# A change to a kernel

A Trainium2 kernel in raw Bass. Each change is traced through the code before it is run; then its result is given, and at the end why.

## The inputs

From the reference program:

~~~python
kernel_name = 'mk_conv_attn_hybrid_d4_conv_nchw96_d88e4c'
~~~

The reference program's inputs, by name, type and shape:

~~~text
x: float32 [4, 96, 64, 64]
L0_conv_kv_w: float32 [192, 96]
L0_conv_q_w: float32 [96, 96]
L0_conv_lepe_w: float32 [96, 1, 5, 5]
L0_conv_lepe_b: float32 [96]
L0_conv_proj_w: float32 [96, 96]
L0_conv_proj_b: float32 [96]
L1_conv_kernel: float32 [96, 96, 3, 3]
L2_attn_Wqkv: float32 [96, 288]
L2_attn_bqkv: float32 [288]
L2_attn_Wff: float32 [96, 96]
L2_attn_bff: float32 [96]
L2_ffn_W1: float32 [384, 96]
L2_ffn_b1: float32 [384]
L2_ffn_W2: float32 [96, 384]
L2_ffn_b2: float32 [96]
L3_attn_w1: float32 [192, 96]
L3_attn_bn1_gamma: float32 [192]
L3_attn_bn1_beta: float32 [192]
L3_attn_bn1_mean: float32 [192]
L3_attn_bn1_var: float32 [192]
L3_attn_r: float32 [192, 192]
L3_attn_i: float32 [192, 192]
L3_attn_rb: float32 [192]
L3_attn_ib: float32 [192]
L3_attn_w2: float32 [96, 192]
L3_attn_bn2_gamma: float32 [96]
L3_attn_bn2_beta: float32 [96]
L3_attn_bn2_mean: float32 [96]
L3_attn_bn2_var: float32 [96]
L3_ffn_W1: float32 [384, 96]
L3_ffn_b1: float32 [384]
L3_ffn_W2: float32 [96, 384]
L3_ffn_b2: float32 [96]
~~~

## The kernel

This version passes the check below. Parts that the changes do not touch are left out, as marked.

~~~python
from contextlib import ExitStack
import concourse.bass as bass
from concourse import mybir
F32 = mybir.dt.float32
F16 = mybir.dt.float16
F8 = mybir.dt.float8e5
ALU = mybir.AluOpType
ACT = mybir.ActivationFunctionType
AX = mybir.AxisListType
B, C, HW = 4, 96, 64
N = HW * HW
LOW = HW // 2
NQ = LOW * LOW
HEADS, HD = 3, 32
CH = 512
NCH = N // CH
# ... lines 17 to 23 stand in the diff
HT = HID // 128
H2 = 2 * C
R = 64
# ... lines 27 to 41 left out
class Phase:
    def __init__(self, nc, ctx, name, sems):
        self.nc = nc
        self.by_name = {s: ctx.enter_context(nc.semaphore(f"{name}_{s}")) for s in sems.split()}
# ... lines 46 to 58 stand in the diff
    raw1 = [m.arena[0:C, i * HID:(i + 1) * HID] for i in range(2)]
    raw2 = [m.arena[:, 2 * HID + i * HT * C:2 * HID + (i + 1) * HT * C] for i in range(2)]
    o = 4 * HID
    rawb = [m.arena[:, o + 4 * i:o + 4 * i + 4] for i in range(2)]
    bnv = m.arena[0:C + 1, o + 16:o + 16 + 4 * H2].rearrange("p (f c) -> p f c", f=4)
# ... lines 64 to 69 stand in the diff
        @block.sync
# ... lines 71 to 76 stand in the diff
            for ap, value in ((m.xn[C:C + 1, :], 1.0), (m.samp, 0.0), (m.dist, 0.0), (m.ones, 1.0), (m.eps, EPS)):
                link(pool.memset(ap, value))
        @block.vector
        def _(dve):
            link = Chain(dve, s["dve"])
            dve.wait_ge(s["loaded"], 16 * len(loads))
            for i in range(2):
                dve.tensor_scalar(m.w1q[:, i, :], raw1[i], 1.0, None, ALU.mult, saturate=False)
# ... lines 85 to 90 stand in the diff
            dve.sem_inc(s["var"], 1)
            dve.wait_ge(s["sqrt"], 2)
            link(dve.reciprocal(bnt, bnv[:, 3, :]))
            link(dve.tensor_tensor(bnt, bnt, bnv[:, 0, :], ALU.mult))
# ... lines 95 to 102 left out
        def _(act):
            act.wait_ge(s["var"], 1)
            act.activation(bnv[:, 3, :], bnv[:, 3, :], ACT.Sqrt).then_inc(s["sqrt"], 1)
# ... lines 106 to 121 stand in the diff
                link = Chain(g, s["pads"])
                for ap, value in pads:
                    link(g.memset(ap, value))
# ... lines 125 to 132 stand in the diff
                    link(ins)
            link(dve.bn_aggr(st[:, 0:2], st[:, 8:8 + 6 * NCH]))
            link(dve.tensor_tensor(st[:, 2:3], st[:, 0:1], st[:, 0:1], ALU.mult))
            link(dve.tensor_tensor(st[:, 1:2], st[:, 1:2], st[:, 2:3], ALU.add))
            dve.sem_inc(s["moments"], 1)
            dve.wait_ge(s["grouped"], 1)
            link(dve.tensor_copy(st[:, 0:2], m.ps[0:C, 0:2]))
            link(dve.tensor_tensor(st[:, 2:3], st[:, 0:1], st[:, 0:1], ALU.mult))
            link(dve.tensor_tensor(st[:, 3:4], st[:, 1:2], st[:, 2:3], ALU.subtract))
# ... lines 142 to 151 stand in the diff
                t2 = t.rearrange("p (a two b) -> p a two b", two=2, b=LOW)
                u = m.arena[0:C, N // 2:N // 2 + NQ].rearrange("p (a b) -> p a b", b=LOW)
                link(dve.tensor_tensor(u, t2[:, :, 0, :], t2[:, :, 1, :], ALU.add))
# ... lines 155 to 157 left out
        def _(pe):
            pe.wait_ge(s["moments"], 1)
            pe.matmul(m.ps[0:C, 0:2], m.gmean[:, :], st[:, 0:2], start=True, stop=True).then_inc(s["grouped"], 1)
        @block.scalar
        def _(act):
# ... lines 163 to 168 stand in the diff
    kq = [("k", h, j) for h in range(HEADS) for j in range(NCH)]
    kq += [("q", h, j) for h in range(HEADS) for j in range(NQ // CH)]
    groups = kq + [("v", 0, j) for j in range(NCH)] + [("t", 0, j) for j in range(NT // 4)]
    samp = m.samp[:, :].rearrange("p (a b) -> p a b", b=SPW)
    def bank(g, p0=0, p1=C, w=CH):
        return m.ps[p0:p1, (g % 8) * CH:(g % 8) * CH + w]
    with nc.Block() as block:
        @block.tensor
        def _(pe):
            for g, (kind, h, j) in enumerate(groups):
                if g >= 8:
                    if g - 8 < len(kq):
                        pe.wait_ge(s["rest"], g - 8 + 1)
                    else:
                        pe.wait_ge(s["high"], g - 8 + 1)
                if kind == "k":
                    ins = pe.matmul(bank(g), m.wk[:, h, :], m.xn[0:C, j * CH:(j + 1) * CH], start=True, stop=True)
                elif kind == "q":
                    rows = CH // LOW
# ... lines 188 to 196 left out
                ins.then_inc(s["product"], 1)
        @block.scalar
        def _(act):
            vp = m.vp.rearrange("p (a b) -> p a b", b=VPW)
            for g, (kind, h, j) in enumerate(groups):
                if kind == "t":
                    continue
                act.wait_ge(s["product"], g + 1)
                if kind == "k":
                    ins = act.activation(m.ks[0:C, h, j * CH:(j + 1) * CH], bank(g), ACT.Copy)
                elif kind == "q":
                    ins = act.activation(m.qs[0:C, h, j * CH:(j + 1) * CH], bank(g), ACT.Copy, scale=scale)
                else:
                    ins = act.activation(vp[:, 2 + RPC * j:2 + RPC * (j + 1), 2:2 + HW],
                                         bank(g).rearrange("p (a b) -> p a b", b=HW), ACT.Copy)
                ins.then_inc(s["high"], 1)
        @block.vector
        def _(dve):
            for g, (kind, h, j) in enumerate(groups):
                if kind == "k":
                    dve.wait_ge(s["high"], g + 1)
                    a = m.ks[64:96, h, j * CH:(j + 1) * CH]
                    dve.tensor_tensor(a, bank(g, 64, 96), a, ALU.subtract).then_inc(s["rest"], 1)
                elif kind == "q":
                    dve.wait_ge(s["high"], g + 1)
                    a = m.qs[32:64, h, j * CH:(j + 1) * CH]
                    dve.scalar_tensor_tensor(out=a, in0=bank(g, 32, 64), scalar=scale, in1=a,
                                             op0=ALU.mult, op1=ALU.subtract).then_inc(s["rest"], 1)
                elif kind == "t":
                    dve.wait_ge(s["product"], g + 1)
                    dve.tensor_copy(m.vt[:, 4 * j:4 * j + 4, :],
                                    bank(g, 0, 128, 4 * C).rearrange("p (a b) -> p a b", b=C)).then_inc(s["rest"], 1)
    ph.clear()
def attention_phase(nc, m, ph):
    s = ph.by_name
    TT = HEADS * NT
# ... lines 233 to 236 left out
    OWN = 3
# ... lines 238 to 244 left out
    def read(eng, k):
        if by_dve(k):
            eng.wait_ge(s["reduced"], dve_has(k))
        else:
            eng.wait_ge(s["copied"], k + 1 - dve_has(k))
    def slot(T):
        return m.ps[:, (T % 2) * 2 * CH:(T % 2 + 1) * 2 * CH]
    def acc(c, g):
        return m.ps[32 * g:32 * g + 32, (4 + c) * CH:(5 + c) * CH]
# ... lines 254 to 256 left out
    def rows_of(tap, slab):
        dy, dx = tap // 5, tap % 5
        return (vp[:, dy + SLAB * slab:dy + SLAB * (slab + 1), dx:dx + HW],
                lepe[:, SLAB * slab:SLAB * (slab + 1), :])
    with nc.Block() as block:
        @block.tensor
        def _(pe):
            def max_product(k):
                h, i = k // NM, k % NM
                if k >= NM:
                    read(pe, k - 2)
                elif k >= 8:
                    read(pe, k - 8)
# ... lines 270 to 287 stand in the diff
                h, t = T // NT, T % NT
                if T >= 2:
                    pe.wait_ge(s["exped"], T - 1)
# ... lines 291 to 297 left out
                for c in range(2):
                    ins = pe.matmul(slot(T)[:, c * CH:(c + 1) * CH], m.ks[0:C + 1, h, t * 128:(t + 1) * 128],
                                    m.qs[0:C + 1, h, c * CH:(c + 1) * CH], start=True, stop=True)
                ins.then_inc(s["scored"], 1)
# ... lines 302 to 310 stand in the diff
                if by_dve(k):
                    return
                M = k // NCH
                i = k % NCH - dve_has(k % NCH)
# ... lines 315 to 317 left out
                act.activation(m.mx[:, M % 2, i, :], mbank(k), ACT.Copy).then_inc(s["copied"], 1)
            for k in range(NM):
                copy_chunk(k)
            for T in range(TT):
                h, t = T // NT, T % NT
                if t == 0:
                    act.wait_ge(s["row_mm"], h + 1)
                    act.activation(m.qs[C:C + 1, h, :], slot(T)[0:1, :], ACT.Copy).then_inc(s["row"], 1)
                act.wait_ge(s["scored"], T + 1)
                if T >= 4:
                    act.wait_ge(s["weighed"], (T - 4) // 2 + 1)
                act.activation(m.e[:, T % 4, :], slot(T), ACT.Exp).then_inc(s["exped"], 1)
# ... lines 330 to 333 left out
        def _(dve):
            link = Chain(dve, s["dve"])
            done = [0]
            def filter_piece():
                p = done[0]
                done[0] += 1
                tap, slab = p // OWN, p % OWN
                src, dst = rows_of(tap, slab)
# ... lines 342 to 344 left out
                else:
                    dve.wait_ge(s["filtered"], p - OWN + 1)
                    dve.scalar_tensor_tensor(out=dst, in0=src, scalar=m.lepew[:, tap:tap + 1], in1=dst,
                                             op0=ALU.mult, op1=ALU.add).then_inc(s["filtered"], 1)
# ... lines 349 to 354 left out
            def fold(M):
                n = NCH - dve_has(NCH - 1)
                v = m.mx[:, M % 2, :, :]
                dve.wait_ge(s["copied"], (M + 1) * n)
# ... lines 359 to 377 left out
            for h in range(HEADS):
                for t in range(NT):
                    if h + 1 < HEADS:
                        max_step((h + 1) * NM + 2 * t)
                        while done[0] < first * (h * NT + t + 1) // ((HEADS - 1) * NT):
                            filter_piece()
# ... lines 384 to 390 stand in the diff
                    fold((h + 2) * MT - 1)
                    close_max(h + 1)
            dve.wait_ge(s["weighed"], TT // 2)
            dve.tensor_copy(m.avs[HEADS - 1], m.ps[:, 4 * CH:6 * CH]).then_inc(s["summed"], 1)
            dve.wait_ge(s["filtered"], TAPS * OWN)
        @block.gpsimd
        def _(pool):
            link = Chain(pool, s["pool"])
            tmp = m.dist.rearrange("p (a b) -> p a b", b=SPW)[:, 1:1 + LOW, 1:1 + LOW]\
                   .rearrange("p (a two) b -> p a two b", two=2)
            def halves(ap):
                return ap.rearrange("p a (two b) -> p a two b", two=2)
            for tap in range(TAPS):
                src, dst = rows_of(tap, OWN)
                src, dst = halves(src), halves(dst)
                weight = m.lepew[:, tap:tap + 1].rearrange("p (a b c) -> p a b c", a=1, b=1)\
                          .broadcast_to([C, SLAB, 2, LOW])
                link(pool.tensor_tensor(tmp, src, weight, ALU.mult))
                if tap == 0:
                    bias = m.lepeb[:, 0:1].rearrange("p (a b c) -> p a b c", a=1, b=1).broadcast_to([C, SLAB, 2, LOW])
                    link(pool.tensor_tensor(dst, tmp, bias, ALU.add))
                else:
                    link(pool.tensor_tensor(dst, dst, tmp, ALU.add))
    ph.clear()
def distribute_phase(nc, m, ph):
    s = ph.by_name
    G = LOW // 4
    dist = m.dist.rearrange("p (a b) -> p a b", b=SPW)
    scale = C ** -0.5
    logits = [m.tiles[:, i * CH:i * CH + 4 * WIN] for i in range(2)]
    probs = [m.tiles[:, (2 + i) * CH:(2 + i) * CH + 4 * WIN] for i in range(3)]
    turned = [m.tiles[0:WIN, (5 + i) * CH:(6 + i) * CH] for i in range(2)]
    windows = [m.vt_flat[0:WIN, 2 * CH + i * 4 * C:2 * CH + (i + 1) * 4 * C] for i in range(4)]
    def bank(b, p=128, w=CH):
        return m.ps[0:p, b * CH:b * CH + w]
# ... lines 426 to 429 left out
    with nc.Block() as block:
# ... lines 431 to 485 left out
        def _(dve):
            link = Chain(dve, s["dve"])
            def divide(c):
                rows = CH // LOW
# ... lines 490 to 495 left out
            def shift(g):
# ... lines 497 to 500 left out
                dve.tensor_tensor(t, rows4(bank(g % 2, 128, 4 * WIN), WIN),
                                  m.negmask.rearrange("p (a w) -> p a w", a=1).broadcast_to([128, 4, WIN]),
                                  ALU.add).then_inc(s["masked"], 1)
                dve.wait_ge(s["masked"], g + 1)
                link(dve.tensor_reduce(m.rowv[:, 0:4], t, AX.X, ALU.max))
                dve.tensor_tensor(t, t, spread(m.rowv[:, 0:4]), ALU.subtract).then_inc(s["shifted"], 1)
            def normalise(g):
# ... lines 508 to 511 left out
                dve.tensor_tensor(p, p, spread(m.rowv[:, 8:12]), ALU.mult).then_inc(s["probs"], 1)
            def add_out(g):
                dve.wait_ge(s["out"], g + 1)
                xc = m.x[:, g * CH:(g + 1) * CH]
                dve.scalar_tensor_tensor(out=xc, in0=bank(6 + g % 2, C), scalar=m.projb[:, 0:1], in1=xc,
                                         op0=ALU.add, op1=ALU.add).then_inc(s["added"], 1)
# ... lines 518 to 528 left out
        def _(act):
            for i in range(G + 3):
                if i < G:
                    act.wait_ge(s["shifted"], i + 1)
                    if i >= 3:
                        act.wait_ge(s["turned"], i - 2)
                    act.activation(probs[i % 3], logits[i % 2], ACT.Exp, scale=scale).then_inc(s["exped"], 1)
                if 0 <= i - 1 < G:
# ... lines 537 to 540 left out
                    act.activation(windows[g % 4], bank(2 + g % 2, WIN, 4 * C), ACT.Copy).then_inc(s["win_sb"], 1)
                if 0 <= i - 2 < G:
                    g = i - 2
                    act.wait_ge(s["turned"], g + 1)
                    if g >= 2:
                        act.wait_ge(s["out"], g - 1)
                    act.activation(turned[g % 2], bank(4 + g % 2, WIN), ACT.Copy).then_inc(s["probs_sb"], 1)
# ... lines 548 to 571 stand in the diff
    G = NCH
    CA = C + 1
    def bank(b, p=128, w=CH):
        return m.ps[0:p, b * CH:b * CH + w]
    def four(ap):
        return ap.rearrange("p (r c) -> p r c", r=4)
    def normed(g):
        return m.xtok[:, (g % 2) * 4 * CA:(g % 2 + 1) * 4 * CA]
    junk = m.arena[:, 0:4 * C]
    with nc.Block() as block:
        @block.tensor
        def _(pe):
            for g in range(G + 1):
                if g < G:
                    if g >= 3:
                        pe.wait_ge(s["normed"], g - 2)
# ... lines 588 to 591 left out
                    ins.then_inc(s["centred"], 1)
                if g >= 1:
                    q = g - 1
                    pe.wait_ge(s["normed"], q + 1)
                    if q >= 2:
                        pe.wait_ge(s["placed"], q - 1)
# ... lines 598 to 600 left out
                    ins.then_inc(s["turned"], 1)
                    if gram:
                        if q == 0:
                            pe.wait_ge(s["ones"], 1)
# ... lines 605 to 609 left out
        def _(act):
            for g in range(G):
                act.wait_ge(s["centred"], g + 1)
                for r in range(4):
                    ins = act.activation(junk[:, r * C:(r + 1) * C], bank(g % 3)[:, r * C:(r + 1) * C], ACT.Square,
                                         accum_out=m.dev[:, 4 * g + r:4 * g + r + 1])
                    ins.then_inc(s["squared"], 1)
                act.wait_ge(s["squared"], 4 * g + 4)
                act.activation(m.dev[:, NT + 4 * g:NT + 4 * g + 4], m.dev[:, 4 * g:4 * g + 4], ACT.Sqrt,
                               bias=m.eps[:, 0:1], scale=1.0 / C).then_inc(s["rooted"], 1)
        @block.vector
        def _(dve):
            def place(q):
                dve.wait_ge(s["turned"], q + 1)
                dve.tensor_copy(out[0:C, q * CH:(q + 1) * CH], bank(3 + q % 2, C))\
                   .then_inc(s["placed"], 1)
            if gram:
                dve.memset(m.xtok.rearrange("p (r c) -> p r c", c=CA)[:, :, C:CA], 1.0).then_inc(s["ones"], 1)
            for g in range(G):
# ... lines 629 to 634 left out
                dve.tensor_tensor(four(normed(g))[:, :, 0:C], four(bank(g % 3, 128, 4 * C)),
                                  inv.rearrange("p (r c) -> p r c", c=1).broadcast_to([128, 4, C]), ALU.mult)\
                   .then_inc(s["normed"], 1)
# ... lines 638 to 641 left out
def linear_attention_phase(nc, m, ph):
# ... lines 643 to 645 left out
    def bank(b, p=128, w=CH):
        return m.ps[0:p, b * CH:b * CH + w]
    with nc.Block() as block:
        @block.tensor
        def _(pe):
            gram, gk, kvt, m2, a = small
            pe.wait_ge(s["step"], 1)
            pe.matmul(bank(3, CA, C), gram, m.wkva[:, 0:C], start=True, stop=True).then_inc(s["small"], 1)
            pe.wait_ge(s["step"], 2)
            pe.matmul(bank(4, C, C), m.wkva[:, C:2 * C], gk[:, 0:C], start=True, stop=True).then_inc(s["small"], 1)
            pe.wait_ge(s["step"], 3)
            pe.matmul(bank(7, C, C), kvt[0:C, 0:C], m.wff[:, :], start=True, stop=True).then_inc(s["small"], 1)
            pe.wait_ge(s["step"], 4)
            pe.matmul(bank(6, CA, C), m.wqt[:, :], m2[0:C, 0:C], start=True, stop=True).then_inc(s["small"], 1)
            pe.wait_ge(s["step"], 5)
            for j in range(NCH):
                if j >= 2:
                    pe.wait_ge(s["added"], j - 1)
                pe.matmul(bank(j % 2, C), a[:, 0:C], m.xn[0:CA, j * CH:(j + 1) * CH], start=True, stop=True)\
                  .then_inc(s["out"], 1)
        @block.vector
        def _(dve):
            gram, gk, kvt, m2, a = small
            dve.tensor_copy(gram, bank(5, CA, CA)).then_inc(s["step"], 1)
            dve.wait_ge(s["small"], 1)
            dve.tensor_copy(gk[:, 0:C], bank(3, CA, C)).then_inc(s["step"], 1)
            dve.wait_ge(s["small"], 2)
            dve.tensor_tensor(kvt[0:C, 0:C], bank(4, C, C), m.bdmask[:, :], ALU.mult).then_inc(s["step"], 1)
            dve.wait_ge(s["small"], 3)
            dve.tensor_copy(m2[0:C, 0:C], bank(7, C, C)).then_inc(s["step"], 1)
            dve.wait_ge(s["small"], 4)
            dve.tensor_copy(a[:, 0:C], bank(6, CA, C)).then_inc(s["step"], 1)
            for j in range(NCH):
                dve.wait_ge(s["out"], j + 1)
                xc = m.x[:, j * CH:(j + 1) * CH]
# ... lines 681 to 687 stand in the diff
    CA = C + 1
    at = [0]
    def place_in_arena(words, dt=F32, p=128):
        a = at[0]
# ... lines 692 to 702 left out
    def bank(b, p=128, w=CH):
        return m.ps[0:p, b * CH:b * CH + w]
# ... lines 705 to 708 left out
    def turn_bank(g):
        return bank(2 + g % 2, C)
    up_banks = m.ps[:, 4 * CH:7 * CH]
# ... lines 712 to 717 stand in the diff
            for i in range(G + 3):
                if i < G:
                    if i >= 2:
                        pe.wait_ge(s["normed"], i - 1)
# ... lines 722 to 724 left out
                    ins.then_inc(s["centred"], 1)
                if 0 <= i - 1 < G:
                    g = i - 1
                    pe.wait_ge(s["normed"], g + 1)
                    if g >= 2:
                        pe.wait_ge(s["placed"], g - 1)
# ... lines 731 to 733 left out
                    ins.then_inc(s["turned"], 1)
                if 0 <= i - 2 < G:
                    g = i - 2
                    pe.wait_ge(s["placed"], g + 1)
                    if g >= 1:
                        pe.wait_ge(s["up"], g)
# ... lines 740 to 742 left out
                    ins.then_inc(s["up_mm"], 1)
                if 0 <= i - 3 < G:
                    g = i - 3
                    pe.wait_ge(s["hidden"], g + 1)
                    if g >= 1:
                        pe.wait_ge(s["down"], g)
# ... lines 749 to 751 left out
                    ins.then_inc(s["down_mm"], 1)
        @block.scalar
        def _(act):
            for i in range(G + 3):
                if i < G:
                    act.wait_ge(s["centred"], i + 1)
                    if i >= 2:
                        act.wait_ge(s["summed"], i - 1)
                    act.activation(sq[i % 2], centre_bank(i), ACT.Square).then_inc(s["squared"], 1)
# ... lines 761 to 770 left out
                if 0 <= i - 3 < G:
# ... lines 772 to 775 left out
                    act.activation(down16[g % 2], down_bank, ACT.Copy).then_inc(s["down"], 1)
        @block.vector
        def _(dve):
            for i in range(G + 3):
                if i < G:
                    dve.wait_ge(s["squared"], i + 1)
                    dve.tensor_reduce(m.dev[:, 4 * i:4 * i + 4], four(sq[i % 2]), AX.X, ALU.add).then_inc(s["summed"], 1)
                if 0 <= i - 1 < G:
                    g = i - 1
                    dve.wait_ge(s["turned"], g + 1)
                    if g >= 2:
                        dve.wait_ge(s["up_mm"], g - 1)
                    dve.tensor_scalar(in8[g % 2], turn_bank(g), 1.0, None, ALU.mult, saturate=False)\
                       .then_inc(s["placed"], 1)
                if i < G:
                    inv = m.dev[:, 2 * NT + 4 * i:2 * NT + 4 * i + 4]
                    dve.wait_ge(s["rooted"], i + 1)
                    dve.reciprocal(inv, m.dev[:, NT + 4 * i:NT + 4 * i + 4]).then_inc(s["inverted"], 1)
                    dve.wait_ge(s["inverted"], i + 1)
                    if i >= 2:
                        dve.wait_ge(s["turned"], i - 1)
                    dve.tensor_tensor(four(tok[i % 2]), four(centre_bank(i)),
                                      inv.rearrange("p (r c) -> p r c", c=1).broadcast_to([128, 4, C]), ALU.mult)\
                       .then_inc(s["normed"], 1)
                if 0 <= i - 2 < G:
                    g = i - 2
                    dve.wait_ge(s["up"], g + 1)
                    for t in range(HT):
                        dve.tensor_scalar(sum16[g % 2][:, t * CH:(t + 1) * CH], up16[g % 2][:, t * CH:(t + 1) * CH],
                                          m.bq[:, f, t:t + 1], None, ALU.add).then_inc(s["biased"], 1)
                    dve.wait_ge(s["biased"], HT * (g + 1))
                    if g >= 2:
                        dve.wait_ge(s["down_mm"], g - 1)
                    dve.tensor_scalar(hid8[g % 2], sum16[g % 2], 0.0, None, ALU.max, saturate=False)\
                       .then_inc(s["hidden"], 1)
                if 0 <= i - 3 < G:
                    g = i - 3
                    dve.wait_ge(s["down"], g + 1)
                    if g >= 2:
                        dve.wait_ge(s["added"], g - 1)
                    dve.tensor_scalar(out16[g % 2], down16[g % 2], m.bq[0:C, f, HT:HT + 1], None, ALU.add)\
                       .then_inc(s["down_biased"], 1)
        @block.gpsimd
        def _(pool):
# ... lines 820 to 825 stand in the diff
    CA = C + 1
    PB = R // 2
    hs, g1, g2 = m.a3[0], m.a3[1], m.a3[0]
    W = PB * H2
# ... lines 830 to 832 left out
    def bank(g, w=CH):
        return m.ps[:, (g % 8) * CH:(g % 8) * CH + w]
    with nc.Block() as block:
        @block.tensor
        def _(pe):
            for g in range(PB // 2):
                if g >= 8:
                    pe.wait_ge(s["hidden"], g - 7)
# ... lines 841 to 844 left out
            for j in range(NS):
                g = PB // 2 + j
                pe.wait_ge(s["hidden"], min(PB // 2, (j + 1) * CH // (2 * H2) + 1))
                if j < 8:
                    pe.wait_ge(s["hidden"], g - 7)
# ... lines 850 to 854 left out
        def _(act):
            for g in range(PB // 2):
                act.wait_ge(s["hid_mm"], g + 1)
                act.activation(hs[:, 2 * g * H2:2 * (g + 1) * H2], bank(g, 2 * H2), ACT.Relu).then_inc(s["hidden"], 1)
        @block.vector
        def _(dve):
            for j in range(NS):
                dve.wait_ge(s["dft_mm"], j + 1)
                dve.tensor_copy(g1[:, j * CH:(j + 1) * CH], bank(PB // 2 + j)).then_inc(s["staged"], 1)
        @block.sync
        def _(sp):
            z = d["spec1"].rearrange("ri (two q) k c -> ri two k q c", two=2)
            for part in range(SPLIT):
                q0, q1 = part * PB // SPLIT, (part + 1) * PB // SPLIT
                sp.wait_ge(s["staged"], NS * (part + 1) // SPLIT)
# ... lines 870 to 883 left out
def mix_phase(nc, m, ph):
# ... lines 885 to 894 left out
    def bank(b):
        return m.ps[:, b * CH:b * CH + W]
    def scale(eng, i, q, scaled, done):
        k0, k1 = PARTS[q]
        rows = R if k0 in (0, K1 - 1) else r2
        dst = (gr, gi)[i]
# ... lines 901 to 909 left out
    with nc.Block() as block:
        @block.gpsimd
        def _(g):
            for q in range(len(PARTS)):
                scale(g, 1, q, s["raw_i"], s["scaled_i"])
        @block.tensor
        def _(pe):
# ... lines 917 to 926 left out
            for p in range(PAIRS):
# ... lines 928 to 932 left out
                for i in range(n):
                    kk = k + i
                    rows = R if kk in (0, K1 - 1) else r2
# ... lines 936 to 994 left out
def inverse_phase(nc, m, d, ph):
    s = ph.by_name
    PB = R // 2
    g3, g4 = m.a3[1], m.a3[0]
    yc = m.yc[0:C, :].rearrange("p (f n) -> p f n", f=2)
    G = PB // 4
    def bank(g, p=C):
        return m.ps[0:p, (g % 8) * CH:(g % 8 + 1) * CH]
    with nc.Block() as block:
        @block.sync
        def _(sp):
            for ri in range(2):
                k0, k1 = ri, K1 - ri
                sp.dma_start(d["spec2"][ri, :, k0:k1, :].rearrange("n k c -> n (k c)"),
                             g3[ri * R:(ri + 1) * R, k0 * H2:k1 * H2]).then_inc(s["stored"], 16)
            sp.wait_ge(s["stored"], 32)
            z = d["spec2"].rearrange("ri (two q) k c -> ri two k q c", two=2)
            for part in range(2):
                q0, q1 = part * PB // 2, (part + 1) * PB // 2
                for par in range(2):
                    for ri, (lo, k0, k1) in enumerate(((0, 0, K1), (K1, 1, K1 - 1))):
                        p = par * R + lo
                        sp.dma_start(g4[p:p + k1 - k0, q0 * H2:q1 * H2].rearrange("k (q c) -> k q c", c=H2),
                                     z[ri, par, k0:k1, q0:q1, :]).then_inc(s["fetched0"] if part == 0 else s["fetched1"], 16)
# ... lines 1019 to 1040 left out
        def _(dve):
            for g in range(2 * G):
                b4, half = g // 2, g % 2
                dst = yc[:, half, :].rearrange("p (i q) -> p q i", q=PB)[:, 4 * b4:4 * b4 + 4, :]
                dve.wait_ge(s["dft_mm"], g + 1)
                dve.tensor_copy(dst, bank(g).rearrange("p (q i) -> p q i", q=4)).then_inc(s["tokens"], 1)
            for j in range(NCH):
                dve.wait_ge(s["shifted"], j + 1)
                xc = m.x[:, j * CH:(j + 1) * CH]
                t = m.work[0:C, (j % 2) * CH:(j % 2 + 1) * CH]
                dve.tensor_tensor(xc, xc, t, ALU.add).then_inc(s["added"], 1)
        @block.scalar
        def _(act):
            for j in range(NCH):
                act.wait_ge(s["out"], j + 1)
                if j >= 2:
                    act.wait_ge(s["added"], j - 1)
# ... lines 1058 to 1070 stand in the diff
            return ctx.enter_context(nc.sbuf_tensor(name, shape, dt))[tuple(slice(None) for _ in shape)]
        m = Memory()
        m.ps = ctx.enter_context(nc.psum_tensor("ps", [128, 8 * CH], F32))[:, :]
        m.x = sb("x_image", [C, N])
        m.xn = sb("x_normed", [C + 1, N])
        m.arena = sb("arena", [128, ARENA])
# ... lines 1077 to 1080 left out
        m.dist = sb("distribution", [C, SPW * SPW])
        m.f1 = sb("dft_first", [128, 128])
# ... lines 1083 to 1089 stand in the diff
        m.sel = sb("half_sums", [128, 64])
        m.bounds = sb("bounds", [128, 2])
        m.ones = sb("ones", [128, 32])
        m.eps = sb("eps", [128, 1])
        m.wk = sb("wk", [C, HEADS, C])
        m.wq = sb("wq", [C, HEADS, C])
        m.wv = sb("wv", [C, C])
        m.proj = sb("proj", [C, C])
# ... lines 1098 to 1104 stand in the diff
        m.bff = sb("bff", [C, 1])
        m.w1a = sb("w1a", [C + 1, H2])
        m.w2 = sb("w2", [C, 2, C])
# ... lines 1108 to 1114 left out
        m.stats = sb("stats", [C, 8 + 6 * NCH])
# ... lines 1116 to 1121 left out
        m.vt = m.arena[:, o:o + NT * C].rearrange("p (t c) -> p t c", c=C)
# ... lines 1123 to 1129 left out
        m.vp = m.arena[0:C, o:o + VPW * VPW]
        o += VPW * VPW
        m.work = m.arena[:, o:o + HEADS * NQ]
# ... lines 1133 to 1172 stand in the diff
            norm_ffn_phase(nc, m, p_ffn, 0)
            token_norm_phase(nc, m, p_ln, m.xn)
# ... lines 1175 to 1188 stand in the diff
    k1 = np.arange(K1)
    f1 = np.zeros((R, 2, 2, R))
    f2 = np.zeros((2, R, R, 2))
# ... lines 1192 to 1206 left out
    ct, st = cs.transpose(2, 1, 0), sn.transpose(2, 1, 0)
# ... lines 1208 to 1225 left out
def kernel(**inp):
# ... lines 1227 to 1230 left out
    arr = constants()
# ... lines 1232 to 1234 left out
    arr["wq"] = np.stack([np.concatenate([q[h].T] * 3, 1) for h in range(HEADS)], 1)
    arr["wv"] = kv[:, 1].reshape(C, C).T
    arr["proj"] = a["L0_conv_proj_w"].T
# ... lines 1238 to 1244 stand in the diff
    arr["wff"] = a["L2_attn_Wff"]
    arr["bff"] = a["L2_attn_bff"][:, None]
    arr["w1"] = a["L3_attn_w1"].T
    arr["w2"] = a["L3_attn_w2"].T.reshape(2, C, C).transpose(1, 0, 2)
    rows = lambda v: np.broadcast_to(v, (C + 1,) + v.shape)
# ... lines 1250 to 1254 left out
    for i, layer in enumerate(("L2_ffn", "L3_ffn")):
        arr[f"ffw1_{i}"] = a[f"{layer}_W1"].T
        arr[f"ffw2_{i}"] = a[f"{layer}_W2"].T.reshape(HT, 128, C).transpose(1, 0, 2).reshape(128, HT * C)
        b = np.zeros((128, 4), np.float32)
# ... lines 1259 to 1265 stand in the diff
         for k, v in arr.items()}
    for k in ("ffw1", "ffw2", "ffb"):
        t[k] = [t.pop(f"{k}_{i}") for i in range(2)]
# ... lines 1269 to 1275 left out
~~~

## The check

Each version is built for the chip and then run in the instruction-level simulator with its race detector on. The run must end, and the outputs must be finite and agree with the reference within bounds. A version can fail by a data race, a semaphore race, a deadlock, NaN or inf, wrong values, a read of memory that it has not written, or a refusal by the build. The simulator fills memory that was never written with NaN and refuses most reads of bytes that still belong to an earlier tile.

## Change 1, to the kernel above

~~~diff
--- before.py
+++ after.py
@@ -17,7 +17,10 @@
 NT = N // 128
 RPC = CH // HW
 VPW = HW + 4
-XPW = HW + 2
+XPR = HW + 2
+XPW = HW + 4
+THIRD = C // 3
+XS, WS = 64.0, 64.0
 SPW = LOW + 2
 WIN = 3 * SPW
 HID = 4 * C
@@ -46,13 +49,18 @@
     def clear(self):
         for s in self.by_name.values():
             self.nc.sync.sem_clear(s)
-def setup_phase(nc, m, d, ph):
+PIECES = 4
+PW = N // PIECES
+def load_image(sp, m, src, p_load):
+    for j in range(PIECES):
+        sp.dma_start(m.x[:, j * PW:(j + 1) * PW], src[:, j * PW:(j + 1) * PW]).then_inc(p_load.by_name["loaded"], 16)
+def setup_phase(nc, m, d, ph, image0, p_load):
     s = ph.by_name
-    loads = [(m.gmean, d["gmean"]), (m.avg, d["avg"]), (m.center, d["center"]), (m.ident, d["ident"]),
+    loads = [(m.gmean, d["gmean"]), (m.center, d["center"]), (m.ident, d["ident"]),
              (m.f1, d["f1"]), (m.f2, d["f2"]), (m.tf, d["tf"]), (m.ui, d["ui"]), (m.negmask, d["negmask"]),
              (m.bdmask, d["bdmask"]), (m.sel, d["sel"]), (m.bounds, d["bounds"]),
              (m.wk, d["wk"]), (m.wq, d["wq"]), (m.wv, d["wv"]), (m.proj, d["proj"]), (m.projb, d["projb"]),
-             (m.lepew, d["lepew"]), (m.lepeb, d["lepeb"]), (m.conv, d["conv"]),
+             (m.lepew, d["lepew"]), (m.lepeb, d["lepeb"]),
              (m.wkva, d["wkva"]), (m.wqt, d["wqt"]), (m.wff, d["wff"]), (m.bff, d["bff"]),
              (m.w1a[0:C, :], d["w1"]), (m.w2, d["w2"]),
              (m.rdid, d["rdid"]), (m.ribias, d["ribias"]), (m.bn2, d["bn2"])]
@@ -64,6 +72,10 @@
     o2 = o + 16 + 4 * H2
     bnt = m.arena[0:C + 1, o2:o2 + H2]
     b8 = m.b8
+    oc = o2 + H2
+    rawc = [m.arena[:, oc + i * 9 * C:oc + (i + 1) * 9 * C].rearrange("p (t c) -> p t c", c=C) for i in range(2)]
+    rawd = m.arena[0:C, oc + 18 * C:oc + 21 * C].rearrange("p (t c) -> p t c", c=C)
+    loads += [(rawc[0], d["conv_a"]), (rawc[1], d["conv_b"]), (rawd, d["conv_c"])]
     loads += [(raw1[i], d["ffw1"][i]) for i in range(2)] + [(raw2[i], d["ffw2"][i]) for i in range(2)]
     loads += [(rawb[i], d["ffb"][i]) for i in range(2)] + [(bnv, d["bn1"])]
     with nc.Block() as block:
@@ -71,6 +83,7 @@
         def _(sp):
             for dst, src in loads:
                 sp.dma_start(dst, src).then_inc(s["loaded"], 16)
+            load_image(sp, m, image0, p_load)
         @block.gpsimd
         def _(pool):
             link = Chain(pool, s["fill"])
@@ -85,6 +98,10 @@
                 dve.tensor_scalar(m.w2q[:, i, :], raw2[i], 1.0, None, ALU.mult, saturate=False)
                 link(dve.tensor_scalar(b8[:, i, :], rawb[i], 1.0, None, ALU.mult, saturate=False))
                 link(dve.tensor_copy(m.bq[:, i, :], b8[:, i, :]))
+            for dst, raw in ((m.conv_a, rawc[0]), (m.conv_b, rawc[1]), (m.conv_c, rawd)):
+                link(dve.tensor_scalar(dst, raw, WS, None, ALU.mult))
+            link(dve.scalar_tensor_tensor(out=m.conv_b[0:C], in0=rawc[1][0:C], scalar=WS, in1=m.conv_a[0:C],
+                                          op0=ALU.mult, op1=ALU.subtract))
             link(dve.tensor_scalar(bnv[:, 3, :], bnv[:, 3, :], EPS, None, ALU.add))
             dve.sem_inc(s["var"], 1)
             link(dve.tensor_scalar(m.bn2[:, 3:4], m.bn2[:, 3:4], EPS, None, ALU.add))
@@ -106,16 +123,10 @@
             act.wait_ge(s["var"], 2)
             act.activation(m.bn2[:, 3:4], m.bn2[:, 3:4], ACT.Sqrt).then_inc(s["sqrt"], 1)
     ph.clear()
-def group_norm_phase(nc, m, ph, dst, load=None, pads=None, pool=False):
+def group_norm_phase(nc, m, ph, p_load=None, pads=None, dst=None):
     s = ph.by_name
     st = m.stats
     with nc.Block() as block:
-        if load is not None:
-            @block.sync
-            def _(sp):
-                for j in range(4):
-                    w = N // 4
-                    sp.dma_start(m.x[:, j * w:(j + 1) * w], load[:, j * w:(j + 1) * w]).then_inc(s["loaded"], 16)
         if pads is not None:
             @block.gpsimd
             def _(g):
@@ -125,8 +136,8 @@
         @block.vector
         def _(dve):
             link = Chain(dve, s["dve"])
-            if load is not None:
-                dve.wait_ge(s["loaded"], 64)
+            if p_load is not None:
+                dve.wait_ge(p_load.by_name["loaded"], 16 * PIECES)
             for j in range(NCH):
                 ins = dve.bn_stats(st[:, 8 + 6 * j:14 + 6 * j], m.x[:, j * CH:(j + 1) * CH])
                 if j == NCH - 1:
@@ -142,10 +153,8 @@
             dve.sem_inc(s["variance"], 1)
             dve.wait_ge(s["sqrt"], 1)
             link(dve.reciprocal(st[:, 4:5], st[:, 5:6]))
-            link(dve.tensor_scalar(dst, m.x[:, :] if len(dst.shape) == 2 else
-                                   m.x[:, :].rearrange("p (a b) -> p a b", a=HW),
-                                   st[:, 0:1], st[:, 4:5], ALU.subtract, ALU.mult))
-            if pool:
+            if dst is not None:
+                link(dve.tensor_scalar(dst, m.x[:, :], st[:, 0:1], st[:, 4:5], ALU.subtract, ALU.mult))
                 v = dst.rearrange("p (a two) -> p a two", two=2)
                 t = m.arena[0:C, 0:N // 2]
                 link(dve.tensor_tensor(t, v[:, :, 0], v[:, :, 1], ALU.add))
@@ -163,6 +172,8 @@
             act.wait_ge(s["variance"], 1)
             act.activation(st[:, 5:6], st[:, 3:4], ACT.Sqrt, bias=m.eps[0:C, 0:1]).then_inc(s["sqrt"], 1)
     ph.clear()
+    if p_load is not None:
+        p_load.clear()
 def projection_phase(nc, m, ph):
     s = ph.by_name
     scale = HD ** -0.5
@@ -270,18 +281,18 @@
                 mt, ch = i // NCH, i % NCH
                 pe.matmul(mbank(k), m.qs[0:C, h, mt * 128:(mt + 1) * 128], m.ks[0:C, h, ch * CH:(ch + 1) * CH],
                           start=True, stop=True).then_inc(s["max_mm"], 1)
-            def weigh(r):
+            def weigh(r, c):
                 h, rr = r // (NT // 2), r % (NT // 2)
                 pe.wait_ge(s["exped"], 2 * r + 2)
                 if rr == 0 and h > 0:
                     pe.wait_ge(s["summed"], h)
-                for c in range(2):
-                    for g in range(4):
-                        t = 2 * rr + g % 2
-                        w = m.vt[:, t, h * HD:(h + 1) * HD] if g < 2 else m.ones[:, 0:32]
-                        ins = pe.matmul(acc(c, g), w, m.e[:, (2 * r + g % 2) % 4, c * CH:(c + 1) * CH],
-                                        start=rr == 0, stop=rr == NT // 2 - 1)
-                ins.then_inc(s["weighed"], 1)
+                for g in range(4):
+                    t = 2 * rr + g % 2
+                    w = m.vt[:, t, h * HD:(h + 1) * HD] if g < 2 else m.ones[:, 0:32]
+                    ins = pe.matmul(acc(c, g), w, m.e[:, (2 * r + g % 2) % 4, c * CH:(c + 1) * CH],
+                                    start=rr == 0, stop=rr == NT // 2 - 1)
+                if c == 1:
+                    ins.then_inc(s["weighed"], 1)
             for k in range(NM):
                 max_product(k)
             for T in range(TT):
@@ -302,9 +313,10 @@
                 if h + 1 < HEADS:
                     max_product((h + 1) * NM + 2 * t)
                     max_product((h + 1) * NM + 2 * t + 1)
-                if T % 2 == 1 and T >= 3:
-                    weigh((T - 3) // 2)
-            weigh(TT // 2 - 1)
+                if T >= 2:
+                    weigh((T - 2) // 2, T % 2)
+            weigh(TT // 2 - 1, 0)
+            weigh(TT // 2 - 1, 1)
         @block.scalar
         def _(act):
             def copy_chunk(k):
@@ -384,7 +396,7 @@
                     else:
                         while done[0] < first + last_head * (t + 1) // NT:
                             filter_piece()
-                    if t == 2 and h > 0:
+                    if t == 1 and h > 0:
                         dve.wait_ge(s["weighed"], h * NT // 2)
                         dve.tensor_copy(m.avs[h - 1], m.ps[:, 4 * CH:6 * CH]).then_inc(s["summed"], 1)
                 if h + 1 < HEADS:
@@ -548,24 +560,72 @@
     ph.clear()
 def conv_phase(nc, m, ph):
     s = ph.by_name
-    xp = m.xpad.rearrange("p (a b) -> p a b", b=XPW)
+    st = m.stats
+    SLABS = 4
+    SR = HW // SLABS
+    def rows(ap, b):
+        return ap.rearrange("p (a b) -> p a b", b=b)
+    stack_a, stack_b, stack_c = rows(m.stack_a, XPW), rows(m.stack_b, XPW), rows(m.stack_c, HW)
+    normed, low = rows(m.normed, HW), rows(m.low, HW)
+    x = rows(m.x[:, :], HW)
     def bank(j):
         return m.ps[0:C, (j % 8) * CH:(j % 8 + 1) * CH]
     with nc.Block() as block:
         @block.tensor
         def _(pe):
             for j in range(NCH):
-                for tap in range(9):
-                    dy, dx = tap // 3, tap % 3
-                    ins = pe.matmul(bank(j), m.conv[:, tap, :], xp[:, RPC * j + dy:RPC * (j + 1) + dy, dx:dx + HW],
-                                    start=tap == 0, stop=tap == 8)
+                slabs = min(SLABS, (RPC * (j + 1)) // SR + 1)
+                pe.wait_ge(s["copied"], slabs)
+                pe.wait_ge(s["placed"], slabs)
+                for dy in range(3):
+                    r0, r1 = RPC * j + dy, RPC * (j + 1) + dy
+                    for dx in range(3):
+                        tap = 3 * dy + dx
+                        pe.matmul(bank(j), m.conv_a[:, tap, :], stack_a[:, r0:r1, 1 + dx:1 + dx + HW],
+                                  start=tap == 0, stop=False)
+                        pe.matmul(bank(j), m.conv_b[:, tap, :], stack_b[:, r0:r1, 1 + dx:1 + dx + HW],
+                                  start=False, stop=False)
+                    ins = pe.matmul(bank(j), m.conv_c[:, dy, :], stack_c[:, r0:r1, :], start=False, stop=dy == 2)
                 ins.then_inc(s["product"], 1)
+        @block.scalar
+        def _(act):
+            for i in range(SLABS):
+                r0, r1 = i * SR, (i + 1) * SR
+                act.wait_ge(s["normed"], i + 1)
+                act.activation(stack_a[0:C, 1 + r0:1 + r1, 2:2 + HW], normed[:, r0:r1, :], ACT.Copy).then_inc(s["high"], 1)
+                act.activation(stack_b[0:C, 1 + r0:1 + r1, 2:2 + HW], normed[:, r0:r1, :], ACT.Copy).then_inc(s["copied"], 1)
         @block.vector
         def _(dve):
-            for j in range(NCH):
+            def norm(i):
+                dve.tensor_scalar(normed[:, i * SR:(i + 1) * SR, :], x[:, i * SR:(i + 1) * SR, :], st[:, 0:1],
+                                  st[:, 6:7], ALU.subtract, ALU.mult).then_inc(s["normed"], 1)
+            def place(i):
+                r0, r1 = i * SR, (i + 1) * SR
+                dve.wait_ge(s["high"], i + 1)
+                dve.tensor_tensor(low[:, r0:r1, :], normed[:, r0:r1, :], stack_a[0:C, 1 + r0:1 + r1, 2:2 + HW],
+                                  ALU.subtract).then_inc(s["low"], 1)
+                dve.wait_ge(s["low"], i + 1)
+                dve.tensor_copy(stack_a[C:128, 1 + r0:1 + r1, 2:2 + HW], low[0:THIRD, r0:r1, :])
+                dve.tensor_copy(stack_b[C:128, 1 + r0:1 + r1, 2:2 + HW], low[THIRD:2 * THIRD, r0:r1, :])
+                third = low[2 * THIRD:C, r0:r1, :]
+                dve.tensor_copy(stack_c[0:THIRD, 1 + r0:1 + r1, 1:HW], third[:, :, 0:HW - 1])
+                dve.tensor_copy(stack_c[THIRD:2 * THIRD, 1 + r0:1 + r1, :], third)
+                dve.tensor_copy(stack_c[2 * THIRD:C, 1 + r0:1 + r1, 0:HW - 1], third[:, :, 1:HW]).then_inc(s["placed"], 1)
+            def add(j):
                 dve.wait_ge(s["product"], j + 1)
                 xc = m.x[:, j * CH:(j + 1) * CH]
-                dve.tensor_tensor(xc, bank(j), xc, ALU.add)
+                dve.scalar_tensor_tensor(out=xc, in0=bank(j), scalar=1 / (XS * WS), in1=xc, op0=ALU.mult, op1=ALU.add)
+            dve.tensor_scalar(st[:, 6:7], st[:, 4:5], XS, None, ALU.mult).then_inc(s["scale"], 1)
+            dve.wait_ge(s["scale"], 1)
+            norm(0)
+            norm(1)
+            for i in range(SLABS):
+                place(i)
+                if i + 2 < SLABS:
+                    norm(i + 2)
+            dve.wait_ge(s["normed"], SLABS)
+            for j in range(NCH):
+                add(j)
     ph.clear()
 def token_norm_phase(nc, m, ph, out, gram=False):
     s = ph.by_name
@@ -681,7 +741,7 @@
                 dve.scalar_tensor_tensor(out=xc, in0=bank(j % 2, C), scalar=m.bff[:, 0:1], in1=xc,
                                          op0=ALU.add, op1=ALU.add).then_inc(s["added"], 1)
     ph.clear()
-def norm_ffn_phase(nc, m, ph, f):
+def norm_ffn_phase(nc, m, ph, f, dst=None, following=None, p_load=None):
     s = ph.by_name
     G = NCH
     W = HT * CH
@@ -712,6 +772,10 @@
     down_bank = bank(7, C)
     def chunk(g):
         return m.x[:, g * CH:(g + 1) * CH]
+    def fetch(sp, j):
+        w = slice(j * PW, (j + 1) * PW)
+        sp.wait_ge(s[f"stored{j}"], 16)
+        sp.dma_start(m.x[:, w], following[:, w]).then_inc(p_load.by_name["loaded"], 16)
     with nc.Block() as block:
         @block.tensor
         def _(pe):
@@ -820,6 +884,16 @@
             for g in range(G):
                 pool.wait_ge(s["down_biased"], g + 1)
                 pool.tensor_tensor(chunk(g), chunk(g), out16[g % 2], ALU.add).then_inc(s["added"], 1)
+        if dst is not None:
+            @block.sync
+            def _(sp):
+                for j in range(PIECES):
+                    w = slice(j * PW, (j + 1) * PW)
+                    sp.wait_ge(s["added"], (j + 1) * G // PIECES)
+                    sp.dma_start(dst[:, w], m.x[:, w]).then_inc(s[f"stored{j}"], 16)
+                    if j >= 1:
+                        fetch(sp, j - 1)
+                fetch(sp, PIECES - 1)
     ph.clear()
 def spectrum_phase(nc, m, d, ph):
     s = ph.by_name
@@ -1058,13 +1132,6 @@
                 t = m.work[0:C, (j % 2) * CH:(j % 2 + 1) * CH]
                 act.activation(t, bank(j), ACT.Identity, bias=m.bn2[:, 1:2], scale=m.bn2[:, 0:1]).then_inc(s["shifted"], 1)
     ph.clear()
-def store_phase(nc, m, ph, dst):
-    with nc.Block() as block:
-        @block.sync
-        def _(sp):
-            sp.dma_start(dst, m.x[:, :]).then_inc(ph.by_name["stored"], 16)
-            sp.wait_ge(ph.by_name["stored"], 16)
-    ph.clear()
 def program(nc, x, out, d):
     with ExitStack() as ctx:
         def sb(name, shape, dt=F32):
@@ -1083,7 +1150,6 @@
         m.f2 = sb("idft_second", [128, 128])
         m.ident = sb("identity", [128, 128])
         m.gmean = sb("group_mean", [C, C])
-        m.avg = sb("channel_mean", [C, C])
         m.center = sb("centering", [C, C])
         m.negmask = sb("neighbour_mask", [128, WIN])
         m.bdmask = sb("head_mask", [C, C])
@@ -1098,7 +1164,9 @@
         m.projb = sb("projb", [C, 1])
         m.lepew = sb("lepew", [C, 25])
         m.lepeb = sb("lepeb", [C, 1])
-        m.conv = sb("conv", [C, 9, C])
+        m.conv_a = sb("conv_high", [128, 9, C], F16)
+        m.conv_b = sb("conv_low", [128, 9, C], F16)
+        m.conv_c = sb("conv_rows", [C, 3, C], F16)
         m.wkva = sb("wkva", [C + 1, 2 * C])
         m.wqt = sb("wqt", [C, C + 1])
         m.wff = sb("wff", [C, C])
@@ -1133,40 +1201,49 @@
         assert o + HEADS * NQ <= ARENA and 3 * K1 * H2 <= o
         m.avs = [m.arena[:, h * N // 2:h * N // 2 + NQ] for h in range(HEADS)]
         m.mx = m.work.bitcast(F16).rearrange("p (t i n) -> p t i n", t=2, i=6)
-        m.xpad = m.arena[0:C, 0:XPW * XPW]
+        m.stack_a, m.stack_b = (m.arena[:, i * XPR * XPW // 2:(i + 1) * XPR * XPW // 2].bitcast(F16) for i in range(2))
+        at = XPR * XPW
+        m.stack_c = m.arena[0:C, at:at + XPR * HW // 2].bitcast(F16)
+        at += XPR * HW // 2
+        m.low = m.arena[0:C, at:at + N // 2].bitcast(F16)
+        at += N // 2
+        m.normed = m.arena[0:C, at:at + N]
         m.a3 = [m.arena[:, i * K1 * H2:(i + 1) * K1 * H2] for i in range(3)]
         m.yc = m.arena[:, K1 * H2:K1 * H2 + 2 * N]
         m.xtok = m.arena[:, CH:CH + 8 * (C + 1)]
-        xp = m.xpad.rearrange("p (a b) -> p a b", b=XPW)
-        pads = [(v, 0.0) for v in (xp[:, 0, :], xp[:, XPW - 1, :], xp[:, :, 0:1], xp[:, :, XPW - 1:XPW])]
+        pads = []
+        for stack in (m.stack_a, m.stack_b):
+            v = stack.rearrange("p (a b) -> p a b", b=XPW)
+            pads += [(w, 0.0) for w in (v[:, 0, :], v[:, XPR - 1, :], v[:, :, 0:2], v[:, :, XPW - 2:XPW])]
+        v = m.stack_c.rearrange("p (a b) -> p a b", b=HW)
+        pads += [(w, 0.0) for w in (v[:, 0, :], v[:, XPR - 1, :], v[0:THIRD, :, 0:1], v[2 * THIRD:C, :, HW - 1:HW])]
         vp = m.vp.rearrange("p (a b) -> p a b", b=VPW)
         pads0 = [(m.ks[C:C + 1, :, :], 1.0)]
         pads0 += [(v, 0.0) for v in (vp[:, 0:2, :], vp[:, VPW - 2:VPW, :], vp[:, :, 0:2], vp[:, :, VPW - 2:VPW])]
         def phase(name, sems):
             return Phase(nc, ctx, name, sems)
         p_setup = phase("setup", "loaded fill dve var sqrt")
-        p_gn = phase("gn", "loaded pads dve moments grouped variance sqrt")
+        p_gn = phase("gn", "pads dve moments grouped variance sqrt")
         p_proj = phase("proj", "product high rest")
         p_att = phase("att", "reduced copied folded max_mm exped summed weighed negmax row_mm row scored filtered dve pool")
         p_dist = phase("dist", "halves divided masked win_sb logits windows probs probs_sb turned added out dve shifted exped")
-        p_conv = phase("conv", "product")
+        p_conv = phase("conv", "scale normed high copied low placed product")
         p_ln = phase("ln", "normed centred squared rooted inverted placed turned gram ones")
         p_lin = phase("lin", "step small added out")
-        p_ffn = phase("ffn", "normed centred squared summed rooted inverted placed turned up up_mm hidden down down_mm biased down_biased added")
+        p_ffn = phase("ffn", "normed centred squared summed rooted inverted placed turned up up_mm hidden down down_mm biased down_biased added stored0 stored1 stored2 stored3")
         p_spec = phase("spec", "hidden hid_mm staged dft_mm stored fetched")
         p_mix = phase("mix", "raw_r raw_i scaled_r scaled_i mixed inv_sb inv_mm minus plus dft_mm second clamped")
         p_inv = phase("inv", "stored fetched0 fetched1 tokens dft_mm out shifted added")
-        p_store = phase("store", "stored")
-        setup_phase(nc, m, d, p_setup)
+        p_load = phase("load", "loaded")
+        setup_phase(nc, m, d, p_setup, x[0], p_load)
         with nc.Fori(0, B) as b:
-            image = bass.ds(b, 1)
-            src = x[image, :, :].rearrange("b c n -> (b c) n")
-            dst = out[image, :, :].rearrange("b c n -> (b c) n")
-            group_norm_phase(nc, m, p_gn, m.xn[0:C, :], load=src, pads=pads0, pool=True)
+            following = x[bass.ds(b + 1, 1), :, :].rearrange("b c n -> (b c) n")
+            dst = out[bass.ds(b, 1), :, :].rearrange("b c n -> (b c) n")
+            group_norm_phase(nc, m, p_gn, p_load, pads0, m.xn[0:C, :])
             projection_phase(nc, m, p_proj)
             attention_phase(nc, m, p_att)
             distribute_phase(nc, m, p_dist)
-            group_norm_phase(nc, m, p_gn, xp[:, 1:1 + HW, 1:1 + HW], pads=pads)
+            group_norm_phase(nc, m, p_gn, pads=pads)
             conv_phase(nc, m, p_conv)
             token_norm_phase(nc, m, p_ln, m.xn, gram=True)
             linear_attention_phase(nc, m, p_lin)
@@ -1175,14 +1252,12 @@
             spectrum_phase(nc, m, d, p_spec)
             mix_phase(nc, m, p_mix)
             inverse_phase(nc, m, d, p_inv)
-            norm_ffn_phase(nc, m, p_ffn, 1)
-            store_phase(nc, m, p_store, dst)
+            norm_ffn_phase(nc, m, p_ffn, 1, dst, following, p_load)
 def constants():
     import numpy as np
     c = {}
     i = np.arange(C)
     c["gmean"] = (i[:, None] // GN_GROUP == i[None, :] // GN_GROUP) / GN_GROUP
-    c["avg"] = np.full((C, C), 1 / C)
     c["center"] = np.eye(C) - 1 / C
     c["ident"] = np.eye(128)
     n = np.arange(R)
@@ -1238,7 +1313,10 @@
     arr["projb"] = a["L0_conv_proj_b"][:, None]
     arr["lepew"] = a["L0_conv_lepe_w"].reshape(C, 25)
     arr["lepeb"] = a["L0_conv_lepe_b"][:, None]
-    arr["conv"] = a["L1_conv_kernel"].transpose(1, 2, 3, 0).reshape(C, 9, C)
+    taps = a["L1_conv_kernel"].transpose(1, 2, 3, 0).reshape(C, 9, C)
+    arr["conv_a"] = np.concatenate([taps, taps[:THIRD]])
+    arr["conv_b"] = np.concatenate([taps, taps[THIRD:2 * THIRD]])
+    arr["conv_c"] = taps[2 * THIRD:].reshape(THIRD, 3, 3, C).transpose(2, 0, 1, 3).reshape(C, 3, C)
     wa = np.concatenate([a["L2_attn_Wqkv"], a["L2_attn_bqkv"][None, :]], 0)
     arr["wkva"] = wa[:, C:]
     arr["wqt"] = wa[:, :C].T
@@ -1259,7 +1337,7 @@
         b[:, :HT] = a[f"{layer}_b1"].reshape(HT, 128).T
         b[:C, HT] = a[f"{layer}_b2"]
         arr[f"ffb_{i}"] = b
-    arr["x"] = a["x"].reshape(B, C, N)
+    arr["x"] = np.concatenate([a["x"], a["x"][:1]]).reshape(B + 1, C, N)
     arr = {k: np.ascontiguousarray(v) for k, v in arr.items()}
     nc = bacc.Bacc("TRN2", target_bir_lowering=False, num_devices=1)
     t = {k: nc.dram_tensor(f"in_{k}", v.shape, mybir.dt.from_np(v.dtype), kind="ExternalInput").ap()
~~~

### Trace

1. The diff in order.
- Constants: XPR=66, XPW=68, THIRD=32, XS=WS=64.
- `load_image`, with PIECES=4 and PW=1024: DMAs into `m.x` on `p_load` `loaded`.
- Setup: raw convolution weights in the arena, `avg` and `conv` dropped, four DVE instructions added, image load added.
- Group norm: the load moves out, `dst` becomes optional, `p_load.clear()` is added.
- Attention: `weigh(r, c)` is split by column half, and the DVE copy of banks 4 and 5 moves from t==2 to t==1.
- Conv: rewritten as fp16 high/low stacks, with seven semaphores.
- FFN: sync stores and prefetches, `stored0..3`.
- `store_phase` removed; tiles `conv_a/b/c`; new arena views and pads.
- Host: `conv_a/b/c`, and `x` with B+1 images.

2. Setup space. `o`=4*384=1536, `bnv` covers 1552 to 2320, `bnt` runs to 2512=`oc`. `rawc` takes 2512 to 3376 and 3376 to 4240, `rawd` 4240 to 4528. Does this overlap raw1/raw2? Those end at 1344, so it does not. Dedicated tiles change by +1728+1728+576-3456-384=+192 bytes per partition, a small growth.

3. Setup values. The new loads join `loads` before `16 * len(loads)` is evaluated. The three scaled copies are linked, so `m.conv_a` and the first `m.conv_b` precede the subtraction. Rows 0:96 of `conv_b` become fp16(64W-high), rows 96:128 keep high(W[32:64]). Both SBUF inputs start at partition 0.

4. Image prefetch, first image. Four DMAs add 64 to `loaded`, and only DVE waits, for `16 * PIECES`=64, before `bn_stats`. A shared semaphore is safe when only the full total is awaited, which matches the Trainium skill's DMA page. Does anything touch `m.x` earlier? No printed setup line does. `p_load.clear()` comes after the group-norm block, whose DVE stream has met 64, and the next increments are issued later by sync.

5. FFN tail. Piece j covers chunks 2j and 2j+1; sync waits `added` at 2, 4, 6, 8. Pool adds chunk g only after `down_biased` g+1, which descends from the centring of g through normed, turned, hidden and down. So the PE read of the chunk is over. The store increments its own `stored{j}`, and `fetch` waits for 16 before overwriting that piece. Order: store0, store1, fetch0, store2, fetch1, store3, fetch2, fetch3. Each store is awaited before `ph.clear()`. The first FFN call leaves `dst` None, so those semaphores stay 0.

6. Is the last prefetch out of bounds? At b=3 the index is 4, and `np.concatenate([a["x"], a["x"][:1]])` gives five images. `loaded` then ends uncleared, with a transfer nobody reads. Within a single run no later wait meets it; output stores have all completed. What a harness says of an unawaited input DMA is not printed.

7. Attention, first trips. NT=32. T=2 runs weigh(0,0) waiting `exped`>=2; T=3 runs weigh(0,1) and increments `weighed` to 1. ACT at T=4 needs `weighed`>=1 before reusing e slot 0. PE's scores at T=4 need only `exped`>=3. No cycle. At T=6 ACT needs 2, issued by PE at T=5.

8. Attention, head boundary. weigh(15,1) falls at T=33, weigh(16,0) at T=34 with `summed`>=1. DVE at h=1, t=1 performs `max_step` first, then waits `weighed`>=16, reached at T=33, and copies banks 4 and 5. PE's maxima at T=34 need chunks 130 and 131, drained by ACT at T=33, which does not wait for that copy. Could the copy meet a PE write to those banks? PE enters them again only after `summed`. Left at t==2 the copy would follow maxima of T=34, so moving it earlier only relaxes the order. The last half pair runs after T=95, bringing `weighed` to 48=TT//2. PE completes matmuls in program order (the skill's TensorE page), so one increment on c==1 covers c==0.

9. Conv storage. Each stack is 66*68/2=2244 words: 0 to 2244 and 2244 to 4488. `stack_c` is 2112 words to 6600, `low` to 8648, `normed` to 12744. `3 * K1 * H2 <= o` bounds the arena from below; with K1=33 for a 64-point half spectrum that is 19008, though the K1 line is left out.

10. Pads. Matmuls read stack columns 1..66 and rows 0..65. Data fills columns 2..65, rows 1..64; the pads cover rows 0 and 65 and columns 0:2 and 66:68 on all 128 partitions. For `stack_c`, dx=0 data fills columns 1..63 with column 0 padded, dx=1 all 64, dx=2 0..62 with column 63 padded. No unwritten byte is read. The memsets are chained and finish in the previous block, whose only other arena user is skipped with `dst` None.

11. Slab waits. RPC=8, SR=16. j=0 reads image rows up to 8, waits 1. j=1 reads up to 16, waits 2. j=2 up to 24, waits 2. j=5 up to 48, waits 4. j=7 gives 5, cut to 4. Each suffices. `placed` sits on the last of five copies; the skill's PSUM page states that the VectorE queue is strict FIFO, which carries the earlier four. ACT's `copied` follows its `high` likewise.

12. Same-engine hazards in conv. `st[:, 6:7]` is guarded by `scale`. place(i) waits `high` i+1, which implies `normed` i+1, then waits `low` i+1 before copying. `low` and `normed` slabs are disjoint. Before add(0), `normed`>=4 closes the overwrite of `m.x` against norm(3). ACT writes partitions 0:96 while DVE writes 96:128: disjoint.

13. Legality. Partition starts are 0, 32, 64, 96 with 32 rows in the shifted copies. Matmul operands are both fp16. Eight outputs use eight banks once, so add(j) meets no later PE write in its bank. `add` has one PSUM and one SBUF tensor.

14. Arithmetic. The sum is Wh*xh+Wl*xh+Wh*xl, where xl's thirds meet `taps[:32]`, `taps[32:64]` and `taps[64:]`. The transpose to (dx, channel, dy, out) puts partition 32*dx+channel, matching the shifts: dx=0 holds x[w-1], dx=2 holds x[w+1]. The factor 64*64 is removed by `1 / (XS * WS)`. Normalised values times 64 stay far inside fp16, and the dropped product Wl*xl is of order 2^-22.

15. Every traced place closes. The riskiest new access is the prefetch over `m.x` during the FFN tail, closed by `sp.wait_ge(s[f"stored{j}"], 16)` and the 64 awaited by DVE. Residual doubt lies in the unawaited last prefetch and in left-out lines that might still name `m.avg`. The expectation is a pass.

Verdict before the run: it passes the check (chance of passing: 80 in 100).

### Result

The version failed with a semaphore race.

~~~text
SemaphoreRace: The program ends on core 0 but no engine of the core is ordered after these semaphore increments. Wait for each on core 0 before the program ends (a plain Pool drain also waits for Pool's own DMAs):
  semaphore $208 load_loaded: SP (I-6061) (incremented it to 48), SP (I-6067) (incremented it to 64)
~~~

## Trying a fix

Step 6 found it: the final `fetch` calls leave `load_loaded` unawaited. SP's I-6061 and I-6067, reaching 48 and 64, are likely pieces 2 and 3 of the last trip. A repair can await 64 after `nc.Fori`; inside the loop it would hold up every trip.

~~~diff
--- before.py
+++ after.py
@@ -1254,4 +1254,9 @@
             inverse_phase(nc, m, d, p_inv)
             norm_ffn_phase(nc, m, p_ffn, 1, dst, following, p_load)
+        with nc.Block() as block:
+            @block.sync
+            def _(sp):
+                sp.wait_ge(p_load.by_name["loaded"], 16 * PIECES)
+        p_load.clear()
 def constants():
     import numpy as np
~~~

The last trip's four prefetches bring `loaded` to exactly 64, since group norm cleared the preceding total, so the SP wait ends and orders all four before the program ends. The clear follows on SP and leaves the semaphore at zero. No tile or semaphore is added. The remaining risk is a wrong value that the end-of-program message hid; the convolution's host layout and scaling agree when recomputed, so a pass is likely. Chance of passing: 90 in 100.

The patched version passed the check.

The run confirms that one wait for 64 after the loop, followed by `p_load.clear()`, closes the race; the patched version was not run on a chip. It cures the fault, since the last DMAs have landed before the program ends. No prefetch overlap between trips is given up. The fifth image is still loaded and discarded. The run did not test the clear apart from the wait.

## Why change 1 failed

The message states the rule for DMAs such as these: every semaphore increment by a DMA must have some engine of the core ordered after it before the program ends. The earlier kernel awaited its loads at 64 in the same trip and its store in `store_phase`.

This run's outputs are already stored, so they would not change. Whether a leftover count or late write would harm a following run is unclear and not run.

The trace in hindsight. Step 6 reached the place and let it go. It wrote "`loaded` then ends uncleared, with a transfer nobody reads" and set it aside with "Within a single run no later wait meets it". It assumed that an increment matters only if a later wait could be met by it. But the check names a semaphore race as a failure of its own, apart from wrong values. Counting shows the gap from the printed code: setup and four trips issue five load sets, and four group-norm waits consume four. The removed `store_phase` also ended with a wait on its own DMA, whereas the new sync stream ends in `fetch(sp, PIECES - 1)` with none after it.

Step 15 then called the prefetch closed by "the 64 awaited by DVE". That holds for the sets consumed by b=0 to 3, not for the one issued in b=3. It listed the unawaited load only as residual doubt.

To carry over. When a load is moved one loop trip ahead, count the sets issued against the sets awaited. Some engine must be ordered after every increment of the set issued by the last trip before the program ends, even if its data is never used. A wait on the set's full count does this.
